# A change to a kernel

A Trainium2 kernel in raw Bass. Each change is traced through the code before it is run; then its result is given, and at the end why.

## The inputs

From the reference program:

~~~python
kernel_name = 'mk_gps_d2_gnn_r32_f79c3d'
~~~

The reference program's inputs, by name, type and shape:

~~~text
x: float32 [625, 256]
src: int32 [20000]
dst: int32 [20000]
L0_gnn_W: float32 [4, 256, 64]
L0_gnn_a_src: float32 [4, 64]
L0_gnn_a_dst: float32 [4, 64]
L0_mix_kln_weight: float32 [8, 1, 32]
L0_mix_kln_bias: float32 [8, 1, 32]
L0_mix_vln_weight: float32 [8, 1, 32]
L0_mix_vln_bias: float32 [8, 1, 32]
L0_ffn_Wr: float32 [256, 8]
L0_ffn_br: float32 [8]
L0_ffn_W1: float32 [8, 256, 256]
L0_ffn_b1: float32 [8, 256]
L0_ffn_g1: float32 [8, 256]
L0_ffn_be1: float32 [8, 256]
L0_ffn_m1: float32 [8, 256]
L0_ffn_v1: float32 [8, 256]
L0_ffn_W2: float32 [8, 256, 256]
L0_ffn_b2: float32 [8, 256]
L0_ffn_g2: float32 [8, 256]
L0_ffn_be2: float32 [8, 256]
L0_ffn_m2: float32 [8, 256]
L0_ffn_v2: float32 [8, 256]
L0_ffn_Wo: float32 [8, 256, 256]
L0_ffn_bo: float32 [8, 256]
L1_gnn_W1: float32 [256, 512]
L1_gnn_b1: float32 [512]
L1_gnn_W2: float32 [512, 512]
L1_gnn_b2: float32 [512]
L1_gnn_W3: float32 [512, 512]
L1_gnn_b3: float32 [512]
L1_gnn_Wfc: float32 [512, 256]
L1_gnn_bfc: float32 [256]
L1_mix_Wq: float32 [256, 8, 256]
L1_mix_bq: float32 [8, 256]
L1_mix_Wk: float32 [256, 8, 256]
L1_mix_bk: float32 [8, 256]
L1_mix_Wv: float32 [256, 8, 256]
L1_mix_bv: float32 [8, 256]
L1_mix_Wo: float32 [8, 256, 256]
L1_mix_bo: float32 [256]
L1_mix_proj: float32 [256, 256]
L1_mix_W1: float32 [256, 256]
L1_mix_bias1: float32 [256]
L1_mix_W2: float32 [256, 256]
L1_mix_bias2: float32 [256]
L1_mix_g1: float32 [256]
L1_mix_beta1: float32 [256]
L1_mix_g2: float32 [256]
L1_mix_beta2: float32 [256]
L1_ffn_router_w1: float32 [256, 128]
L1_ffn_router_b1: float32 [128]
L1_ffn_router_w2: float32 [128, 6]
L1_ffn_router_b2: float32 [6]
L1_ffn_expert_w1: float32 [6, 256, 256]
L1_ffn_expert_b1: float32 [6, 256]
L1_ffn_expert_w2: float32 [6, 256, 256]
L1_ffn_expert_b2: float32 [6, 256]
L1_ffn_expert_w3: float32 [6, 256, 256]
L1_ffn_expert_b3: float32 [6, 256]
~~~

## The kernel

This version passes the check below. Parts that the changes do not touch are left out, as marked.

~~~python
from contextlib import ExitStack
import numpy as np
import concourse.bass as bass
from concourse import mybir
F32 = mybir.dt.float32
F16 = mybir.dt.float16
F32R = mybir.dt.float32r
BF16 = mybir.dt.bfloat16
I32 = mybir.dt.int32
ALU = mybir.AluOpType
ACT = mybir.ActivationFunctionType
AX = mybir.AxisListType
N = 625
R = 125
T = N // R
# ... lines 16 to 43 left out
    def add(self, instruction):
        self.count += 1
        instruction.then_inc(self.sem, 1)
    def settle(self):
        self.eng.wait_ge(self.sem, self.count)
# ... lines 49 to 53 left out
    def parts(self, name, shape):
        return self.sb(name + "_hi", shape, F32R), self.sb(name + "_lo", shape, F32R)
    def ps(self, name, shape):
        return self.ctx.enter_context(self.nc.psum_tensor(f"{self.part}_{name}", shape, F32))
    def sem(self, name):
        return self.nc.alloc_semaphore(f"{self.part}_{name}")
def rows(ap):
    return ap.rearrange("(t p) d -> p t d", p=R)
def spread(ap, n):
    return ap.rearrange("(a d) -> a d", a=1).to_broadcast([n, ap.shape[0]])
def halves(ap):
    return ap.rearrange("p (c n) -> p c n", c=2)
def rest(engine, parts, whole, at=()):
    hi, lo = parts
    at = at or slice(None)
    return engine.tensor_tensor(lo[at], whole[at], hi[at].bitcast(F32), ALU.subtract)
def product(pe, nc, outs, blocks, left, right, left_low=(), right_low=(), more=False):
    for n, (i, j) in enumerate(PASSES):
        if n == 1 and left_low:
            pe.wait_ge(*left_low)
        if n == 2 and right_low:
            pe.wait_ge(*right_low)
        for k in range(blocks):
            for to, at in outs:
                mm = nc.tensor.matmul(to, left(i, k), right(j, k)[:, at], start=n == 0 and k == 0,
                                      stop=n == 2 and k == blocks - 1 and not more)
# ... lines 80 to 92 stand in the diff
        nc.vector.tensor_scalar(dst[:, t, :], src[:, t, :], w.mv[:, t, 0:1], w.rstd[:, t:t + 1],
                                ALU.subtract, ALU.mult).then_inc(done, 1)
def normalize(nc, own, w, nth, src, dst, done):
    moments(nc, own, w, src)
    standardize(nc, own, w, nth, src, dst, done)
def deviation(nc, own, w, nth, eps):
    own.eng.wait_ge(w.var_ready, nth + 1)
    own.add(nc.gpsimd.tensor_single_scalar(w.rstd[:], w.mv[:, :, 1], eps, ALU.add))
    own.settle()
    nc.gpsimd.tensor_tensor(w.rstd[:], w.rstd[:], w.minus_half[:], ALU.pow).then_inc(w.rstd_ready, 1)
def count_edges_and_mix(nc, inp, g):
    with ExitStack() as ctx:
        a = Scope(nc, ctx, "count")
        dst_i, src_i = a.sb("dst_i", [EP, CHUNKS], I32), a.sb("src_i", [EP, CHUNKS], I32)
        dst_f, src_f = a.sb("dst_f", [EP, CHUNKS]), a.sb("src_f", [EP, CHUNKS])
        in_high, field, column = (a.sb(n, [EP, CHUNKS]) for n in ("in_high", "field", "column"))
        neg_field, neg_column = a.sb("neg_field", [EP, CHUNKS]), a.sb("neg_column", [EP, CHUNKS])
        node_no = a.sb("node_no", [EP, N + 1], F16)
        away = a.sb("away", [EP, len(SCALAR_HOT), LO + 1], F16)
        hot_dst = a.sb("hot_dst", [EP, GROUP, N + 1], BF16)
        hot_src = a.sb("hot_src", [EP, GROUP, LO + 1], BF16)
        packed = a.sb("packed", [R, 2, T, LO], I32)
        total = a.sb("total", [R, T, N], I32)
        total_lo, total_hi = total[:, :, 0:LO], total[:, :, LO:N]
        low, high = a.sb("low", [R, T, LO], I32), a.sb("high", [R, T, LO], I32)
        w_gat = a.sb("w_gat", [P, KB, GH, GO])
# ... lines 119 to 134 left out
        xn_ready, xt_mm, xt_ready, h_mm, h_ready = (a.sem(n) for n in ("xn_ready", "xt_mm", "xt_ready", "h_mm", "h_ready"))
# ... lines 136 to 140 left out
        def _(sp):
            sp.dma_start(dst_i[:], inp["dst"].rearrange("(p c) -> p c", p=EP)).then_inc(edges_in, 16)
            sp.dma_start(src_i[:], inp["src"].rearrange("(p c) -> p c", p=EP)).then_inc(edges_in, 16)
# ... lines 144 to 151 left out
        def _(pool_eng):
            own = Own(pool_eng, pool)
# ... lines 154 to 156 left out
            pool_eng.wait_ge(consts, 2)
# ... lines 158 to 164 left out
            def add_counts(n):
                pool_eng.wait_ge(decoded, n + 1)
                if n >= 2:
                    pool_eng.wait_ge(summed, n - 1)
# ... lines 169 to 172 left out
            deviation(nc, own, g, 0, 1e-5)
            pool_eng.wait_ge(xn_ready, T)
            nc.gpsimd.tensor_tensor(g.x1[:], g.x[:], g.xn[:], ALU.add).then_inc(base, 1)
            pool_eng.wait_ge(sq_ready, 1)
# ... lines 177 to 181 left out
            pool_eng.wait_ge(dn_ready, 1)
            pool_eng.wait_ge(mix_in, 64)
# ... lines 184 to 192 left out
        def _(dve):
# ... lines 194 to 205 left out
            def one_hots(group, i, last=False, src=True):
# ... lines 207 to 213 left out
                if src:
# ... lines 215 to 217 left out
            def one_hot_group(group):
                one_hots(group, 0)
                with dve.Fori(0, (GROUP - 2) // UNROLL) as i:
                    for j in range(UNROLL):
                        one_hots(group, i * UNROLL + (j + 1), src=j not in SCALAR_HOT)
# ... lines 223 to 232 left out
            normalize(nc, own, g, 0, g.x, g.xn, xn_ready)
            one_hot_group(1)
            decode(0)
            dve.wait_ge(xn_ready, T)
            heads = g.xn[:].rearrange("p t (h o) -> p t h o", o=MO)
# ... lines 238 to 264 left out
            for t in range(T):
                dve.wait_ge(out_mm, min(t // 2 * 2 + 2, T))
                nc.vector.tensor_tensor(g.x1[:, t], g.x1[:, t], aux[t // 2][0:R, (t % 2) * D:(t % 2 + 1) * D], ALU.add)
# ... lines 268 to 329 left out
        def _(pe):
# ... lines 331 to 360 left out
            pe.wait_ge(xn_ready, T)
            pe.wait_ge(consts, 3)
            for t in range(T):
                for k in range(KB):
                    bank, at = (aux[2 * k], t * R) if t < 4 else (aux[1], k * R)
                    mm = nc.tensor.transpose(bank[:, at:at + R], g.xn[:, t, k * P:(k + 1) * P], g.ident[0:R, 0:R])
# ... lines 367 to 390 left out
def attend(nc, inp, g):
    with ExitStack() as ctx:
# ... lines 393 to 422 left out
        def _(pool_eng):
            own = Own(pool_eng, pool)
            nc.gpsimd.tensor_single_scalar(src_leak[:], g.score_src[:], LEAK, ALU.mult).then_inc(leaked, 1)
            for i in range(3):
                nc.gpsimd.memset(diag[:, i, N:NF], 0.0)
            for n, (kind, h) in enumerate(ORDER):
                if kind != SRC:
                    pool_eng.wait_ge(level_ready, h + 1)
                if n >= 3:
                    pool_eng.wait_ge(row_mm, n - 2)
                score = (g.score_src, above, below)[kind]
                nc.gpsimd.tensor_tensor(diag[:, n % 3, 0:N].rearrange("p (t j) -> p t j", t=T),
                                        g.ident[0:R, 0:R].unsqueeze(1).to_broadcast([R, T, R]),
                                        score[:, :, h:h + 1].to_broadcast([R, T, R]), ALU.mult).then_inc(diag_made, 1)
            own.add(nc.gpsimd.memset(exponent[:], -0.5))
            pool_eng.wait_ge(par_ready, 1)
            bias, scale, shift, mean, var = (g.affine[:, :, i] for i in range(len(BATCH_NORM)))
            own.add(nc.gpsimd.tensor_single_scalar(var, var, 1e-3, ALU.add))
            own.add(nc.gpsimd.tensor_tensor(bias, bias, mean, ALU.subtract))
            own.settle()
            own.add(nc.gpsimd.tensor_tensor(var, var, exponent[:], ALU.pow))
            own.settle()
            own.add(nc.gpsimd.tensor_tensor(scale, scale, var, ALU.mult))
            own.settle()
            own.add(nc.gpsimd.tensor_tensor(bias, bias, scale, ALU.mult))
            own.settle()
            nc.gpsimd.tensor_tensor(bias, bias, shift, ALU.add)
            pool_eng.wait_ge(degrees, T)
# ... lines 451 to 456 stand in the diff
                for s in range(T):
                    if s >= 3:
                        pe.wait_ge(copied, s - 2)
                    for t in range(T):
                        to = TURN[s % 3][0:R, t // 4, (t % 4) * R:(t % 4 + 1) * R]
                        mm = nc.tensor.transpose(to, g.edges[:, t, s * R:(s + 1) * R], g.ident[0:R, 0:R])
                    mm.then_inc(turned, 1)
            def row(kind, h):
                n = ORDER.index((kind, h))
                pe.wait_ge(diag_made, n + 1)
                if kind == SRC:
                    if h:
                        pe.wait_ge(maxed, T * h)
                elif h == 0:
                    pe.wait_ge(copied, T)
                else:
                    pe.wait_ge(above_used if kind == ABOVE else below_used, T * h)
                for c in range(2):
                    mm = nc.tensor.matmul(slot[kind][0:R, c, 0:CH], g.ones[0:R, 0:R], diag[:, n % 3, c * CH:(c + 1) * CH],
                                          start=True, stop=True)
                mm.then_inc(row_mm, 1)
            def aggregate(h):
                if h == GH - 1:
                    pe.wait_ge(maxed, T * GH)
                elif h:
# ... lines 482 to 554 left out
        def _(dve):
# ... lines 556 to 580 left out
                    dve.wait_ge(below_used, T * h + s + 1)
                    b = h % 2
                    own.add(nc.vector.tensor_tensor(e_pos[:, b, s], e_pos[:, b, s], e_neg[:, b, s], ALU.max))
                    own.settle()
                    nc.vector.scalar_tensor_tensor(e_pos[:, b, s], e_pos[:, b, s], 1.0, g.edgesT[:, s], ALU.min, ALU.mult).then_inc(weights, 1)
            def finish(h):
                dve.wait_ge(back_mm, h + 1)
                b = h % 2
                sums = SUMS[h][0:R, 0, 0:T * (GO + 1)].rearrange("p (t o) -> p t o", t=T)
                own.add(nc.vector.tensor_single_scalar(den[:, b], sums[:, :, GO], 1e-9, ALU.max))
                own.settle()
                own.add(nc.vector.reciprocal(den[:, b], den[:, b]))
                own.settle()
                nc.vector.tensor_tensor(agg[:, b], sums[:, :, 0:GO], den[:, b].unsqueeze(2).to_broadcast([R, T, GO]), ALU.mult).then_inc(agg_used, 1)
                dve.wait_ge(agg_used, h + 1)
                to = g.x1[:, :, h * GO:(h + 1) * GO]
                own.add(nc.vector.scalar_tensor_tensor(to, agg[:, b], 0.0, to, ALU.max, ALU.add))
            levels(0)
            levels(1)
            weigh(0)
            levels(2)
            weigh(1)
            finish(0)
            levels(3)
            weigh(2)
            finish(1)
# ... lines 607 to 612 stand in the diff
        self.xn, self.x1 = a.sb("xn", [R, T, D]), a.sb("x1", [R, T, D])
        self.xT = a.sb("xT", [P, KB, NF])
        self.edges = a.sb("edges", [R, T, NF])
        self.deg = a.sb("deg", [R, T])
        self.affine = a.sb("affine", [P, 2, len(BATCH_NORM), KB * E0])
        self.stats, self.mv = a.sb("stats", [R, T, 6]), a.sb("mv", [R, T, 2])
        self.rstd, self.minus_half = a.sb("rstd", [R, T]), a.sb("minus_half", [R, T])
        self.var_ready, self.rstd_ready = a.sem("var_ready"), a.sem("rstd_ready")
def share_attention(g, a):
    g.x = a.sb("x", [R, T, D])
    g.edgesT = a.sb("edgesT", [R, T, NF])
    g.h = a.sb("h", [R, T, GH, GO + 1])
    g.score_src, g.score_dst = a.sb("score_src", [R, T, GH]), a.sb("score_dst", [R, T, GH])
def share_layer1(g, a):
    g.xn_parts = a.parts("xn", [R, T, D])
    g.adj = a.parts("adj", [R, T, NF])
    g.att = a.sb("att", [R, T, D])
def run_experts(nc, inp, g, layer, nth):
    pre = f"L{layer}_ffn_"
    top2 = layer == 1
    names = ("expert_w1", "expert_w2", "expert_w3") if top2 else ("W1", "W2", "Wo")
    W = [inp[pre + n] for n in names]
    E = W[0].shape[0]
    PAIRS = E // 2
    BANKS = (T + 1) // 2
    with ExitStack() as ctx:
# ... lines 639 to 644 left out
        gate_w = a.sb("gate_w", [P, KB, P if top2 else E])
# ... lines 646 to 658 left out
        rt = [a.ps(f"rt{i}", [P, BANK]) for i in range(BANKS)]
        aux = a.ps("aux", [P, BANK])
        par_in, gate_in, w_in = a.sem("par_in"), a.sem("gate_in"), [a.sem(f"w_in{s}") for s in range(2)]
        xn_ready, xt_mm, xt_ready, xt_hi = (a.sem(n) for n in ("xn_ready", "xt_mm", "xt_ready", "xt_hi"))
# ... lines 663 to 666 left out
        fm_done, fm_free, rt_done, rt_free = (a.sem(n) for n in ("fm_done", "fm_free", "rt_done", "rt_free"))
        w_hi, w_lo, hid_hi, hid_lo, xt_lo, pads = (a.sem(n) for n in ("w_hi", "w_lo", "hid_hi", "hid_lo", "xt_lo", "pads"))
# ... lines 669 to 671 left out
        def _(sp):
            def load(e, s):
                for m in range(3):
                    sp.dma_start(raw[s][m][:], W[m][e].rearrange("(k p) h -> p k h", p=P)).then_inc(w_in[s], 16)
            load(0, 0)
            if top2:
                for m in range(2):
                    sp.dma_start(par[:, m], inp[pre + f"expert_b{m + 1}"]).then_inc(par_in, 16)
                sp.dma_start(gate_w[:], inp[pre + "router_w1"].rearrange("(k p) h -> p k h", p=P)).then_inc(gate_in, 16)
                sp.dma_start(gate_w2[:], inp[pre + "router_w2"]).then_inc(gate_in, 16)
                sp.dma_start(gate_b1[:], inp[pre + "router_b1"].rearrange("(p a) -> p a", a=1)).then_inc(gate_in, 16)
                sp.dma_start(gate_b[:], spread(inp[pre + "router_b2"], R)).then_inc(gate_in, 16)
                sp.dma_start(b3[:], inp[pre + "expert_b3"]).then_inc(gate_in, 16)
            else:
                sp.dma_start(gate_w[:], inp[pre + "Wr"].rearrange("(k p) e -> p k e", p=P)).then_inc(gate_in, 16)
                sp.dma_start(gate_b[:], spread(inp[pre + "br"], R)).then_inc(gate_in, 16)
                sp.dma_start(b3[:], inp[pre + "bo"]).then_inc(gate_in, 16)
            load(1, 1)
            with sp.Fori(0, PAIRS - 1) as i:
                for s in range(2):
                    for m in range(3):
                        sp.wait_ge(w_lo, i * 6 + (3 * s + m + 1))
                        sp.dma_start(raw[s][m][:], W[m][bass.ds(i * 2 + (2 + s), 1)].rearrange("e (k p) h -> p (e k) h", p=P)).then_inc(w_in[s], 16)
        GATE_IN = 80 if top2 else 48
        @block.gpsimd
        def _(pool_eng):
# ... lines 698 to 704 stand in the diff
            for k in range(KB):
                pool_eng.wait_ge(xt_lo, k + 1)
                nc.gpsimd.tensor_tensor(g.xT[:, k], xT_parts[0][:, k].bitcast(F32), xT_parts[1][:, k].bitcast(F32), ALU.add).then_inc(xt_ready, 1)
            if top2:
                nc.gpsimd.iota(order[:], [[-1, E]], base=E, channel_multiplier=0,
                               allow_small_or_imprecise_dtypes=True).then_inc(order_ready, 1)
            def split_weights(e, s):
                for m in range(3):
                    pool_eng.wait_ge(w_hi, e * 3 + (m + 1))
                    rest(nc.gpsimd, w[s][m], raw[s][m]).then_inc(w_lo, 1)
            split_weights(1, 1)
# ... lines 716 to 725 stand in the diff
                    ins = nc.vector.tensor_tensor(xT_parts[1][:, k, at], fm[k][:, c, 0:at.stop - at.start],
                                                  xT_parts[0][:, k, at].bitcast(F32), ALU.subtract)
                ins.then_inc(xt_lo, 1)
            def split_weights(e, s, m, first=False):
                if not first:
                    dve.wait_ge(*((fm_done, e * 4 + (2 * m - 6)) if m < 2 else (rt_done, e * BANKS - BANKS)))
                dve.wait_ge(w_in[s], (e - s) * 24 + 48 if not first else 48)
                nc.vector.tensor_copy(w[s][m][0][:], raw[s][m][:]).then_inc(w_hi, 1)
            def hidden_rest(e, m):
                for k in range(KB):
                    dve.wait_ge(fm_free, e * 4 + (2 * m + k + 1))
                    rest(nc.vector, hid_parts[m], hid[m], (slice(None), k)).then_inc(hid_lo, 1)
            hidden_rest(0, 0)
            for m in range(3):
                split_weights(1, 1, m, first=True)
            dve.wait_ge(gate_in, GATE_IN)
            dve.wait_ge(logit_mm, 1)
            own.add(nc.vector.tensor_tensor(logit[:], aux[0:R, 0:T * E].rearrange("p (t e) -> p t e", t=T),
                                            gate_b[:].unsqueeze(1).to_broadcast([R, T, E]), ALU.add))
            own.settle()
            own.add(nc.vector.tensor_reduce(big[:], logit[:], AX.X, ALU.max))
            own.settle()
            nc.vector.tensor_tensor(logit[:], logit[:], big[:].unsqueeze(2).to_broadcast([R, T, E]), ALU.subtract).then_inc(shifted, 1)
            dve.wait_ge(exped, 1)
            own.add(nc.vector.tensor_reduce(sums[:], prob[:], AX.X, ALU.add))
# ... lines 751 to 755 left out
            def make_gates(source):
                for b in range(BANKS):
                    at = slice(2 * b, min(2 * b + 2, T))
                    nc.vector.tensor_tensor(gate[:, at], source[:, at], sums[:, at].unsqueeze(2).to_broadcast([R, at.stop - at.start, E]),
                                            ALU.mult).then_inc(rt_free, 1)
            if not top2:
# ... lines 762 to 771 left out
                    own.settle()
                    own.add(nc.vector.tensor_reduce(big[:], cand[:], AX.X, ALU.max))
                    own.settle()
                    own.add(nc.vector.tensor_tensor(one[:], cand[:], over_experts(big), ALU.is_equal))
                    own.settle()
                dve.wait_ge(order_ready, 1)
                pick(one1, best)
                own.add(nc.vector.scalar_tensor_tensor(prob[:], one1[:], -2.0, prob[:], ALU.mult, ALU.add))
                own.settle()
                pick(one2, second)
                nc.vector.tensor_tensor(second[:], second[:], best[:], ALU.subtract).then_inc(shifted, 1)
                dve.wait_ge(exped, 2)
                own.add(nc.vector.tensor_single_scalar(sums[:], second[:], 1.0, ALU.add))
                own.settle()
                own.add(nc.vector.reciprocal(sums[:], sums[:]))
                own.add(nc.vector.tensor_tensor(one2[:], one2[:], over_experts(second), ALU.mult))
                own.settle()
                own.add(nc.vector.tensor_tensor(one1[:], one1[:], one2[:], ALU.add))
                own.settle()
                make_gates(one1)
            def add_expert(e, first_use=0):
                for b in range(BANKS):
                    dve.wait_ge(rt_done, e * BANKS + (first_use + b + 1))
                    dve.wait_ge(rt_free, e * BANKS + (first_use + b + 1))
                    for t in range(2 * b, min(2 * b + 2, T)):
                        at = t % 2 * D
# ... lines 798 to 803 stand in the diff
                    split_weights(e + 2, s, 0)
                if not last:
                    hidden_rest(e + 1, 0)
                if more:
                    split_weights(e + 2, s, 1)
                if last:
                    for b in range(BANKS):
                        n = min(2, T - 2 * b)
                        dve.wait_ge(rt_done, e * BANKS + b + 1)
                        dve.wait_ge(rt_free, e * BANKS + b + 1)
                        to = g.x1[:, 2 * b:2 * b + n]
                        nc.vector.tensor_tensor(to, to, rt[b][0:R, 0:n * D].rearrange("p (t d) -> p t d", t=n), ALU.add).then_inc(rt_free, 1)
                add_expert(e, BANKS if last else 0)
                if more:
                    split_weights(e + 2, s, 2)
            with dve.Fori(0, PAIRS - 1) as i:
                expert(i * 2, 0)
# ... lines 821 to 826 stand in the diff
                act.wait_ge(par_mm, 1)
                nc.scalar.copy(par_col[:].rearrange("p m e -> p (m e)"), rt[0][:, 0:2 * KB * E]).then_inc(par_ready, 1)
            act.wait_ge(w_in[0], 48)
            for m in range(3):
                nc.scalar.copy(w[0][m][0][:], raw[0][m][:]).then_inc(w_hi, 1)
            for k in range(KB):
                act.wait_ge(xt_mm, k + 1)
                nc.scalar.copy(xT_parts[0][:, k, 0:4 * R], fm[k][:, 0, 0:4 * R])
                nc.scalar.copy(xT_parts[0][:, k, 4 * R:N], fm[k][:, 1, 0:R]).then_inc(xt_hi, 1)
            if top2:
                act.wait_ge(par_ready, 1)
            def unload(e, m):
                for k in range(KB):
                    act.wait_ge(fm_done, e * 4 + (2 * m + k + 1))
                    at = bass.ds(e + k * E, 1)
                    bias, scale = (par_col[:, m, at], 1.0) if top2 else (g.affine[:, m, 0, at], g.affine[:, m, 1, at])
                    for to, done in ((hid_parts[m][0], hid_hi), (hid[m], fm_free)):
                        nc.scalar.activation(halves(to[:, k]), fm[k][:, :, 0:CH], ACT.Relu,
                                             bias=bias, scale=scale).then_inc(done, 1)
            unload(0, 0)
            act.wait_ge(gate_in, GATE_IN)
            if top2:
                act.wait_ge(rh_mm, 1)
                for c in range(2):
                    ins = nc.scalar.activation(rh[:, c * CH:(c + 1) * CH], rt[c][:, 0:CH], ACT.Relu, bias=gate_b1[:])
                ins.then_inc(rh_ready, 1)
            act.wait_ge(shifted, 1)
            nc.scalar.activation(prob[:], logit[:], ACT.Exp).then_inc(exped, 1)
            if top2:
# ... lines 856 to 868 left out
        def _(pe):
            if top2:
# ... lines 871 to 876 left out
            for k in range(KB):
                for t in range(T):
                    pe.wait_ge(xn_ready, t + 1)
                    mm = nc.tensor.transpose(fm[k][:, t // 4, t % 4 * R:(t % 4 + 1) * R], g.xn[:, t, k * P:(k + 1) * P], g.ident[0:R, 0:R])
                mm.then_inc(xt_mm, 1)
            def hidden(e, m, s, first=False):
                src, src_lo = (xT_parts, xt_lo) if m == 0 else (hid_parts[0], hid_lo)
                for f in range(KB):
# ... lines 885 to 887 left out
                    if not first:
                        pe.wait_ge(fm_free, e * 4 + (2 * m + f - 1))
                    for n, (i, j) in enumerate(PASSES):
                        if f == 0 and n == 0:
                            pe.wait_ge(w_hi, e * 3 + (m + 1))
                        elif f == 0 and i:
                            pe.wait_ge(w_lo, e * 3 + (m + 1))
                        for k in range(KB):
                            if f == 0 and m == 1 and n == 0:
                                pe.wait_ge(hid_hi, e * 4 + (k + 1))
                            elif f == 0 and j:
                                pe.wait_ge(src_lo, e * 4 + (k + 1) if m else k + 1)
                            for c in range(2):
                                mm = nc.tensor.matmul(fm[f][:, c, 0:CH], w[s][m][i][:, k, f * P:(f + 1) * P], src[j][:, k, c * CH:(c + 1) * CH],
                                                      start=n == 0 and k == 0, stop=n == 2 and k == KB - 1)
                    mm.then_inc(fm_done, 1)
            def last_layer(e, s, first_use=0):
                pe.wait_ge(hid_lo, e * 4 + 4)
                pe.wait_ge(w_lo, e * 3 + 3)
                for t in range(T):
                    b, at = t // 2, t % 2 * D
                    if t % 2 == 0:
                        pe.wait_ge(rt_free, e * BANKS + (first_use + b + 1))
                    for n, (i, j) in enumerate(PASSES):
                        for k in range(KB):
                            mm = nc.tensor.matmul(rt[b][0:R, at:at + D], hid_parts[1][j][:, k, t * R:(t + 1) * R], w[s][2][i][:, k],
                                                  start=n == 0 and k == 0, stop=n == 2 and k == KB - 1)
                    if t % 2 or t == T - 1:
                        mm.then_inc(rt_done, 1)
            hidden(0, 0, 0, first=True)
            pe.wait_ge(gate_in, GATE_IN)
            pe.wait_ge(xt_ready, KB)
            if top2:
                pe.wait_ge(par_ready, 1)
                for k in range(KB):
                    for c in range(2):
                        mm = nc.tensor.matmul(rt[c][:, 0:CH], gate_w[:, k], g.xT[:, k, c * CH:(c + 1) * CH], start=k == 0, stop=k == KB - 1)
                mm.then_inc(rh_mm, 1)
                pe.wait_ge(rh_ready, 1)
                for t in range(T):
                    mm = nc.tensor.matmul(aux[0:R, t * E:(t + 1) * E], rh[:, t * R:(t + 1) * R], gate_w2[:], start=True, stop=True)
            else:
                for t in range(T):
                    for k in range(KB):
                        mm = nc.tensor.matmul(aux[0:R, t * E:(t + 1) * E], g.xT[:, k, t * R:(t + 1) * R], gate_w[:, k], start=k == 0, stop=k == KB - 1)
            mm.then_inc(logit_mm, 1)
            def pair(e):
                hidden(e, 1, 0)
                hidden(e + 1, 0, 1)
                last_layer(e, 0)
                hidden(e + 1, 1, 1)
                hidden(e + 2, 0, 0)
                last_layer(e + 1, 1)
            with pe.Fori(0, PAIRS - 1) as i:
                pair(i * 2)
            for t in range(4):
                mm = nc.tensor.transpose(aux[0:E, t * R:(t + 1) * R], gate[:, t], g.ident[0:R, 0:R])
            mm.then_inc(gt_mm, 1)
# ... lines 946 to 952 left out
            for t in range(T):
                if t % 2 == 0:
                    pe.wait_ge(rt_free, (E - 1) * BANKS + t // 2 + 1)
# ... lines 956 to 958 left out
            last_layer(E - 1, 1, BANKS)
def run_heads(nc, inp, g, nth):
# ... lines 961 to 968 left out
    with ExitStack() as ctx:
# ... lines 970 to 983 left out
        exp_k, exp_q = g.xn, g.xT
# ... lines 985 to 996 left out
        (xn_ready, xt_mm, xt_hi, xt_lo, consts, proj_mm, proj_hi, proj_lo, hb_mm, hb_ready, fm_done, fm_free, squared, qk_lo,
         summed, aux_done, sqk_ready, uk_done, uk_exp, pk_ready, pq_ready, px_done, px_hi, px_lo, kvt_done,
         kvt_whole, kvt_hi, kvt_lo, z_ready, z_bias_ready, q_sum_ready, kvo_done, kvo_hi, kvo_lo, out_done, out_free, rec_ready, vec, pool, diag_ready, dinv_mm,
         loops_added, adj_ready, adj_hi) = (a.sem(n) for n in (
             "xn_ready", "xt_mm", "xt_hi", "xt_lo", "consts", "proj_mm", "proj_hi", "proj_lo", "hb_mm", "hb_ready",
# ... lines 1002 to 1006 left out
        def _(sp):
            def load(h, m):
                if m == WO:
                    src = inp["L1_mix_Wo"][bass.ds(h, 1)].rearrange("a (k p) d -> p (a k) d", p=P)
                else:
                    src = inp["L1_mix_" + ("Wq", "Wk", "Wv")[m]][:, bass.ds(h, 1)].rearrange("(k p) a m -> p k (a m)", p=P)
                sp.dma_start(raw[m][:], src).then_inc(w_in[m], 16)
            load(0, WK)
            load(0, WQ)
            sp.dma_start(proj[:], inp["L1_mix_proj"].rearrange("(k p) d -> p k d", p=P)).then_inc(proj_in, 16)
            for i, n in enumerate(("bq", "bk", "bv")):
                sp.dma_start(hb[:, i], inp["L1_mix_" + n]).then_inc(bias_in, 16)
            sp.dma_start(bo[:], spread(inp["L1_mix_bo"], R)).then_inc(bias_in, 16)
            load(0, WV)
            load(0, WO)
            with sp.Fori(0, H - 1) as h:
                for m in (WK, WQ, WV, WO):
                    sp.wait_ge(w_lo[m], h + 1)
                    load(h + 1, m)
        @block.gpsimd
        def _(pool_eng):
            own = Own(pool_eng, pool)
            nc.gpsimd.memset(dinv_diag[:, N:NF], 0.0).then_inc(consts, 1)
            nc.gpsimd.memset(minus[:], -0.5).then_inc(consts, 1)
            nc.gpsimd.memset(minus_all[:].bitcast(F32), -0.5).then_inc(consts, 1)
            nc.gpsimd.memset(ones_all[:].bitcast(F32), 1.0).then_inc(consts, 1)
            for part in range(2):
                nc.gpsimd.memset(xT[part][:, :, N:NF].bitcast(F32), 0.0).then_inc(consts, 1)
                nc.gpsimd.memset(kvo[part][:, :, D + 1:ROW].bitcast(F32), 0.0).then_inc(consts, 1)
# ... lines 1036 to 1042 stand in the diff
            def qk_low(h, what, f):
                pool_eng.wait_ge(fm_free, h * 6 + (2 * what + f + 1))
                parts, whole = ((kT_parts, kT), (qT_parts, qT))[what]
                rest(nc.gpsimd, parts, whole, (slice(None), f)).then_inc(qk_lo, 1)
            def next_head(h):
                weights_low(h, WK)
                weights_low(h, WQ)
                weights_low(h, WV)
                qk_low(h, 0, 0)
                qk_low(h, 0, 1)
                weights_low(h, WO)
                qk_low(h, 1, 0)
                qk_low(h, 1, 1)
            weights_low(0, WK)
            weights_low(0, WQ)
            for what in range(2):
                for f in range(KB):
                    qk_low(0, what, f)
            weights_low(0, WV)
            weights_low(0, WO)
            with pool_eng.Fori(0, H - 1) as h:
                next_head(h + 1)
            for t in range(T):
                pool_eng.wait_ge(adj_hi, t + 1)
                rest(nc.gpsimd, g.adj, g.edges, (slice(None), t))
# ... lines 1068 to 1074 stand in the diff
                                    g.deg[:].unsqueeze(2).to_broadcast([R, T, R]), ALU.mult).then_inc(diag_ready, 1)
            for k in range(KB):
                dve.wait_ge(xt_hi, k + 1)
                for c, at in ((0, slice(0, 4 * R)), (1, slice(4 * R, N))):
                    ins = nc.vector.tensor_tensor(xT[1][:, k, at], fm[k][:, c, 0:at.stop - at.start], xT[0][:, k, at].bitcast(F32), ALU.subtract)
                ins.then_inc(xt_lo, 1)
            dve.wait_ge(proj_hi, 1)
            nc.vector.tensor_tensor(projT[1][:].rearrange("p k m -> p (k m)"), rt[0][:],
                                    projT[0][:].rearrange("p k m -> p (k m)").bitcast(F32), ALU.subtract).then_inc(proj_lo, 1)
            dve.wait_ge(dinv_mm, 1)
            for c in range(2):
                nc.vector.tensor_copy(dinv_row[:, c * CH:(c + 1) * CH], rt[1 + c][0:R, 0:CH]).then_inc(dinv_mm, 1)
            def sum_squares(h, what):
                dve.wait_ge(squared, h * 4 + (2 * what + 2))
                sq, to = (k_sq, k_sum) if what == 0 else (q_sq, q_sum)
                nc.vector.tensor_tensor(to[:], sq[:, 0], sq[:, 1], ALU.add).then_inc(summed, 1)
                if what:
                    dve.wait_ge(summed, h * 2 + 2)
                    nc.vector.tensor_copy(q_sum_parts[0][:], q_sum[:]).then_inc(q_sum_ready, 1)
                    dve.wait_ge(q_sum_ready, h * 2 + 1)
                    rest(nc.vector, q_sum_parts, q_sum).then_inc(q_sum_ready, 1)
            sum_squares(0, 0)
            dve.wait_ge(bias_in, 64)
            dve.wait_ge(xn_ready, T)
            for t in range(T):
                nc.vector.tensor_tensor(g.att[:, t], g.xn[:, t], bo[:], ALU.add).then_inc(out_free, 1)
            own.add(nc.vector.tensor_copy(g.xn_parts[0][:], g.xn[:]))
            sum_squares(0, 1)
            own.settle()
            own.add(rest(nc.vector, g.xn_parts, g.xn))
# ... lines 1105 to 1231 left out
        def _(pe):
# ... lines 1233 to 1243 left out
            for k in range(KB):
                for t in range(T):
                    pe.wait_ge(xn_ready, t + 1)
                    mm = nc.tensor.transpose(fm[k][:, t // 4, t % 4 * R:(t % 4 + 1) * R], g.xn[:, t, k * P:(k + 1) * P], g.ident[0:R, 0:R])
# ... lines 1248 to 1332 left out
def convolve(nc, inp, g, nth):
# ... lines 1334 to 1337 left out
    with ExitStack() as ctx:
# ... lines 1339 to 1346 left out
        nrm, attT, ffT = g.xn, a.sb("attT", [P, KB, NF]), a.sb("ffT", [P, KB, NF])
# ... lines 1348 to 1358 left out
        (zeros, w_hi, w_lo, agg_hi, h3_whole_ready, norm_done, att_ready, at_mm, at_ready, ff_mm,
         row_mm, row_added, row_hi, row_lo, vec, pool) = (a.sem(n) for n in (
             "zeros", "w_hi", "w_lo", "agg_hi", "h3_whole_ready", "norm_done", "att_ready", "at_mm",
             "at_ready", "ff_mm", "row_mm", "row_added", "row_hi", "row_lo", "vec", "pool"))
        block = ctx.enter_context(nc.Block())
        @block.sync
        def _(sp):
            def load(i):
                sp.dma_start(raw[i], inp["L1_gnn_" + ("W1", "W2", "W3", "Wfc")[i]].rearrange("(k p) d -> p k d", p=P)).then_inc(w_in[i], 16)
            load(0)
            for i in range(2):
                sp.dma_start(bg[:, i], spread(inp[f"L1_gnn_b{i + 1}"], R)).then_inc(bias_in, 16)
            sp.dma_start(bg3[:], inp["L1_gnn_b3"].rearrange("(k p) -> p k", p=P), allow_slow_non_contiguous=True).then_inc(bias_in, 16)
            load(1)
            for i, n in enumerate(("mix_g1", "mix_beta1", "mix_bias2", "mix_g2", "mix_beta2", "gnn_bfc")):
                sp.dma_start(vecs[:, i], spread(inp["L1_" + n], R)).then_inc(ff_in, 16)
            sp.dma_start(b_ff[:], inp["L1_mix_bias1"].rearrange("(k p) -> p k", p=P), allow_slow_non_contiguous=True).then_inc(ff_in, 16)
            for i in range(2):
                sp.dma_start(w_ff[i][:], inp[f"L1_mix_W{i + 1}"].rearrange("(k p) d -> p k d", p=P)).then_inc(ff_in, 16)
            sp.wait_ge(w_lo, 1)
            load(3)
            sp.wait_ge(w_lo, 2)
            load(2)
        FF_IN, BIAS_IN = 16 * 9, 16 * 3
        @block.gpsimd
        def _(pool_eng):
            own = Own(pool_eng, pool)
            nc.gpsimd.memset(attT[:, :, N:NF], 0.0).then_inc(zeros, 1)
            for i in range(4):
                pool_eng.wait_ge(w_hi, i + 1)
                nc.gpsimd.tensor_tensor(wg[i][1][:], raw[i], wg[i][0][:].bitcast(F32), ALU.subtract).then_inc(w_lo, 1)
# ... lines 1390 to 1395 stand in the diff
            def agg_low(first, f):
                dve.wait_ge(agg_hi, (first if first < FF else first - KB) + f + 1)
                u = first + f
                nc.vector.tensor_tensor(halves(aggT[1][:, f]), fm[u % 2][:, :, 0:CH], halves(aggT[0][:, f].bitcast(F32)),
                                        ALU.subtract).then_inc(fm_free[u % 2], 1)
            def hidden_rows(layer):
                def low(t):
                    v = T * layer + t
                    dve.wait_ge(row_hi, v + 1)
                    nc.vector.scalar_tensor_tensor(hid[1][:, t], row[:, v % 2], 0.0, hid[0][:, t].bitcast(F32),
                                                   ALU.max, ALU.subtract).then_inc(row_lo, 1)
                for t in range(T):
                    v = T * layer + t
                    dve.wait_ge(row_mm, v + 1)
                    if v >= 2:
                        dve.wait_ge(row_lo, v - 1)
                    nc.vector.tensor_tensor(row[:, v % 2], rt[v % 3][0:R, 0:DH], bg[:, layer], ALU.add).then_inc(row_added, 1)
                    if t:
                        low(t - 1)
                low(T - 1)
            def everywhere(i):
                return vecs[:, i].unsqueeze(1).to_broadcast([R, T, D])
            def affine(n, scale, shift, out, done):
                dve.wait_ge(norm_done, T * (n + 1))
                own.add(nc.vector.tensor_tensor(nrm[:], nrm[:], everywhere(scale), ALU.mult))
                own.settle()
# ... lines 1422 to 1427 left out
            moments(nc, own, g, g.att)
            agg_low(AGG1, 1)
            standardize(nc, own, g, nth, g.att, nrm, norm_done)
# ... lines 1431 to 1434 left out
            own.add(nc.vector.tensor_tensor(g.x1[:], g.x1[:], everywhere(5), ALU.add))
            hidden_rows(1)
            dve.wait_ge(at_ready, 3)
            own.add(nc.vector.tensor_tensor(g.att[:], g.att[:], everywhere(2), ALU.add))
            own.settle()
            for f in range(HB):
                agg_low(AGG2, f)
            for b in range(3):
                n = min(2, T - 2 * b)
                dve.wait_ge(ff_mm, b + 1)
                to = g.att[:, 2 * b:2 * b + n]
                nc.vector.tensor_tensor(to, to, aux[0:R, 0:n * D].rearrange("p (t d) -> p t d", t=n), ALU.add).then_inc(att_ready, 1)
            def h3_low(f):
                u = H3 + f
                dve.wait_ge(fm_free[u % 2], u // 2 + 1)
                nc.vector.tensor_tensor(h3T[1][:, f], h3_whole[:, f % 2], h3T[0][:, f].bitcast(F32), ALU.subtract).then_inc(row_lo, 1)
            dve.wait_ge(att_ready, 4)
            moments(nc, own, g, g.att)
            h3_low(0)
            standardize(nc, own, g, nth + 1, g.att, nrm, norm_done)
            h3_low(1)
            affine(1, 3, 4, nrm, att_ready)
            h3_low(2)
            dve.wait_ge(att_ready, 5)
            own.add(nc.vector.tensor_tensor(g.x1[:], g.x1[:], nrm[:], ALU.add))
            h3_low(3)
            own.settle()
            for t in range(T):
# ... lines 1463 to 1468 stand in the diff
                act.wait_ge(w_in[i], 16)
                nc.scalar.copy(wg[i][0][:], raw[i]).then_inc(w_hi, 1)
            def agg_high(first, f):
                u = first + f
                act.wait_ge(fm_done, u + 1)
                nc.scalar.copy(halves(aggT[0][:, f]), fm[u % 2][:, :, 0:CH]).then_inc(agg_hi, 1)
            def hidden_high(layer):
                for t in range(T):
                    v = T * layer + t
                    act.wait_ge(row_added, v + 1)
                    nc.scalar.activation(hid[0][:, t], row[:, v % 2], ACT.Relu).then_inc(row_hi, 1)
            agg_high(AGG0, 0)
            weights_high(0)
            agg_high(AGG0, 1)
            weights_high(1)
            hidden_high(0)
            for f in range(HB):
                agg_high(AGG1, f)
            for n in range(3):
                act.wait_ge(at_mm, n + 1)
                if n < 2:
                    nc.scalar.copy(attT[:, n, 0:4 * R], aux[:, 0:4 * R]).then_inc(at_ready, 1)
                else:
                    nc.scalar.copy(attT[:, :, 4 * R:N], aux[:, 0:KB * R].rearrange("p (k j) -> p k j", k=KB)).then_inc(at_ready, 1)
            weights_high(2)
# ... lines 1494 to 1511 left out
        def _(pe):
# ... lines 1513 to 1516 left out
            def spread_edges(first, n, src, src_low=()):
                for f in range(n):
                    outs = next_fm(first + f)
                    product(pe, nc, outs, T, lambda i, t: src[i][:, t, f * P:(f + 1) * P], lambda j, t: g.adj[j][:, t],
                            left_low=src_low).then_inc(fm_done, 1)
            def to_rows(layer, blocks, src, w, cols):
                for t in range(T):
                    v = T * layer + t
                    if v >= 3:
                        pe.wait_ge(row_added, v - 2)
                    product(pe, nc, [(rt[v % 3][0:R, 0:cols], slice(0, cols))], blocks,
                            lambda i, k: src[i][:, k, t * R:(t + 1) * R], lambda j, k: w[j][:, k]).then_inc(row_mm, 1)
# ... lines 1529 to 1573 left out
def store(nc, g, out):
    with ExitStack() as ctx:
# ... lines 1576 to 1579 left out
        def _(sp):
            sp.dma_start(rows(out), g.x1[:]).then_inc(stored, 16)
# ... lines 1582 to 1597 left out
def kernel(**inputs):
# ... lines 1599 to 1602 left out
    for name, value in inputs.items():
        value = np.ascontiguousarray(value)
        arrays[f"in_{name}"] = value
        inp[name] = nc.dram_tensor(f"in_{name}", value.shape, mybir.dt.from_np(value.dtype), kind="ExternalInput").ap()
# ... lines 1607 to 1609 left out
~~~

## The check

Each version is built for the chip and then run in the instruction-level simulator with its race detector on. The run must end, and the outputs must be finite and agree with the reference within bounds. A version can fail by a data race, a semaphore race, a deadlock, NaN or inf, wrong values, a read of memory that it has not written, or a refusal by the build. The simulator fills memory that was never written with NaN and refuses most reads of bytes that still belong to an earlier tile.

## Change 1, to the kernel above

~~~diff
--- before.py
+++ after.py
@@ -80,13 +80,17 @@
     return mm
 def both_halves(bank_pair):
     return [(bank_pair[:, c, 0:CH], slice(c * CH, (c + 1) * CH)) for c in range(2)]
-def moments(nc, own, w, src):
-    for t in range(T):
-        own.add(nc.vector.bn_stats(w.stats[:, t, :], src[:, t, :]))
+def tile_moments(nc, own, w, src, t):
+    own.add(nc.vector.bn_stats(w.stats[:, t, :], src[:, t, :]))
+def all_moments(nc, own, w):
     own.settle()
     for t in range(T):
         ins = nc.vector.bn_aggr(w.mv[:, t, :], w.stats[:, t, :])
     ins.then_inc(w.var_ready, 1)
+def moments(nc, own, w, src):
+    for t in range(T):
+        tile_moments(nc, own, w, src, t)
+    all_moments(nc, own, w)
 def standardize(nc, own, w, nth, src, dst, done):
     own.eng.wait_ge(w.rstd_ready, nth + 1)
     for t in range(T):
@@ -451,6 +455,7 @@
             nc.gpsimd.tensor_single_scalar(g.deg[:], g.deg[:], 1.0, ALU.add).then_inc(degrees, 1)
             pool_eng.wait_ge(degrees, T + 1)
             nc.gpsimd.tensor_tensor(g.deg[:], g.deg[:], g.minus_half[:], ALU.pow)
+            deviation(nc, own, g, 1, 1e-5)
         @block.tensor
         def _(pe):
             def turn_edges():
@@ -607,6 +612,8 @@
             weigh(3)
             finish(2)
             finish(3)
+            own.settle()
+            moments(nc, own, g, g.x1)
 class Shared:
     def __init__(self, a):
         self.ident, self.ones = a.sb("ident", [P, P]), a.sb("ones", [P, P])
@@ -698,7 +705,6 @@
             own = Own(pool_eng, pool)
             for part in range(2):
                 nc.gpsimd.memset(xT_parts[part][:, :, N:NF].bitcast(F32), 0.0).then_inc(pads, 1)
-            deviation(nc, own, g, nth, 1e-5)
             for m in range(3):
                 pool_eng.wait_ge(w_hi, m + 1)
                 rest(nc.gpsimd, w[0][m], raw[0][m]).then_inc(w_lo, 1)
@@ -716,10 +722,12 @@
             with pool_eng.Fori(0, PAIRS - 1) as i:
                 split_weights(i * 2 + 2, 0)
                 split_weights(i * 2 + 3, 1)
+            if not top2:
+                deviation(nc, own, g, nth + 1, 1e-5)
         @block.vector
         def _(dve):
             own = Own(dve, vec)
-            normalize(nc, own, g, nth, g.x1, g.xn, xn_ready)
+            standardize(nc, own, g, nth, g.x1, g.xn, xn_ready)
             for k in range(KB):
                 dve.wait_ge(xt_hi, k + 1)
                 for c, at in ((0, slice(0, 4 * R)), (1, slice(4 * R, N))):
@@ -798,6 +806,10 @@
                         ins = nc.vector.scalar_tensor_tensor(g.x1[:, t], rt[b][0:R, at:at + D], gate[:, t, bass.ds(e, 1)], g.x1[:, t],
                                                              ALU.mult, ALU.add)
                     ins.then_inc(rt_free, 1)
+                    if first_use and not top2:
+                        dve.wait_ge(rt_free, (E + 1) * BANKS + b + 1)
+                        for t in range(2 * b, min(2 * b + 2, T)):
+                            tile_moments(nc, own, g, g.x1, t)
             def expert(e, s, more=True, last=False):
                 hidden_rest(e, 1)
                 if more:
@@ -821,6 +833,8 @@
                 expert(i * 2 + 1, 1)
             expert(E - 2, 0, more=False)
             expert(E - 1, 1, more=False, last=True)
+            if not top2:
+                all_moments(nc, own, g)
         @block.scalar
         def _(act):
             if top2:
@@ -1036,7 +1050,6 @@
             for t in range(T):
                 at = slice(t * R, (t + 1) * R)
                 nc.gpsimd.tensor_tensor(g.edges[:, t, at], g.edges[:, t, at], g.ident[0:R, 0:R], ALU.add).then_inc(loops_added, 1)
-            deviation(nc, own, g, nth, 1e-5)
             def weights_low(h, m):
                 pool_eng.wait_ge(w_hi[m], h + 1)
                 rest(nc.gpsimd, wgt[m], raw[m]).then_inc(w_lo[m], 1)
@@ -1068,7 +1081,7 @@
         @block.vector
         def _(dve):
             own = Own(dve, vec)
-            normalize(nc, own, g, nth, g.x1, g.xn, xn_ready)
+            standardize(nc, own, g, nth, g.x1, g.xn, xn_ready)
             dve.wait_ge(consts, 8)
             nc.vector.tensor_tensor(dinv_diag[:, 0:N].rearrange("p (t j) -> p t j", t=T),
                                     g.ident[0:R, 0:R].unsqueeze(1).to_broadcast([R, T, R]),
@@ -1390,6 +1403,7 @@
                 if i == 1:
                     deviation(nc, own, g, nth, 1e-6)
             deviation(nc, own, g, nth + 1, 1e-6)
+            deviation(nc, own, g, nth + 2, 1e-5)
         @block.vector
         def _(dve):
             own = Own(dve, vec)
@@ -1463,6 +1477,9 @@
                 v = 2 * T + t
                 dve.wait_ge(row_mm, v + 1)
                 nc.vector.tensor_tensor(g.x1[:, t], g.x1[:, t], rt[v % 3][0:R, 0:D], ALU.add).then_inc(row_added, 1)
+                dve.wait_ge(row_added, v + 1)
+                tile_moments(nc, own, g, g.x1, t)
+            all_moments(nc, own, g)
         @block.scalar
         def _(act):
             def weights_high(i):
~~~

### Trace

1. Hunks in order.
 - `moments` is split into `tile_moments` (one `bn_stats` into `w.stats[:, t, :]`) and `all_moments` (settle, T `bn_aggr` into `w.mv`, one increment of `var_ready`). `moments` calls both.
 - attend, Pool: adds `deviation(nc, own, g, 1, 1e-5)` at the tail (`g.mv`, `g.rstd`, `var_ready`, `rstd_ready`).
 - attend, DVE: adds `own.settle()` and `moments(nc, own, g, g.x1)`.
 - run_experts, Pool: the leading `deviation` goes; a trailing `deviation(nth + 1)` is added when `not top2`.
 - run_experts, DVE: `normalize` becomes `standardize`; `add_expert` gains a wait on `rt_free` and `tile_moments` under `first_use and not top2`; `all_moments` at the end when `not top2`.
 - run_heads: Pool loses `deviation`; DVE `normalize` becomes `standardize`.
 - convolve: Pool gains `deviation(nth + 2, 1e-5)`; the DVE's last loop gains a wait on `row_added` and `tile_moments`, then `all_moments`.

2. Does the split alter `moments`? The order is still T `bn_stats`, `own.settle()`, T `bn_aggr`, increment on the last. The expansion is the same, so the callers in count and convolve are unchanged.

3. Do the `var_ready` and `rstd_ready` numbers still match? `deviation(nth)` waits `var_ready >= nth + 1`, and `standardize(nth)` waits `rstd_ready >= nth + 1`.
 - Count uses 0: var 1, rstd 1.
 - attend makes var 2; its deviation 1 waits 2 and raises rstd to 2.
 - Experts with layer 0 and nth = 1 wait rstd 2. The tail makes var 3, and deviation nth+1 = 2 waits 3 and raises rstd to 3.
 - Heads with nth = 2 wait 3.
 - Convolve with nth = 3 makes var 4 and 5 with deviations 3 and 4, then the tail makes var 6, and deviation 5 waits 6.
 - Experts with layer 1 and nth = 5 wait rstd 6; no deviation and no moments follow.

 The nth values are passed in `gps_two_layers`, which is left out. They fit the old scheme, in which each norm used the next number (count 0, experts 1, heads 2, convolve 3 and 4, experts 5). The eps values move with them: 1e-5 for experts, heads and experts, and 1e-6 kept for convolve's own two.

4. attend, DVE. Are all writes of `g.x1` finished before `bn_stats` reads? `finish(h)` writes `g.x1[:, :, h*GO:(h+1)*GO]` through `own.add(nc.vector.scalar_tensor_tensor(to, ...))`. The Trainium skill's Vector page warns that a same-engine read after write needs a semaphore. The new `own.settle()` waits for the whole `own.count`, the write of `finish(3)` included. That settle closes it. The `bn_stats` to `bn_aggr` edge has the settle inside `all_moments`.

5. attend, Pool. The preceding instruction writes `g.deg` without an increment; deviation does not touch `g.deg`. It reads `g.mv` after `var_ready >= 2`, adds eps into `g.rstd`, settles on Pool's own count and applies `pow`. `own` exists in that function, and `g.minus_half` is already read by the deg line. Could Pool block something by waiting? It is Pool's last work, and after `finish(3)` the DVE waits only on its own semaphore. No cycle. Operands are SBUF, so Pool is legal.

6. run_experts start. `standardize` reads `g.x1`, `g.mv` and `g.rstd`. For layer 0 all three were finished in attend, with `rstd_ready` waited for. Did the removed block carry another order? Its Pool wait on `var_ready` guarded only rstd. Pool's next lines wait on `w_hi` for `rest(nc.gpsimd, w[0][m], raw[0][m])`, so nothing else leaned on it. Pool's `own` now has no use in layer 1, which is harmless. Does x1 change between? attend's last x1 write precedes its moments, and the first printed write in experts is `add_expert`, after `standardize`. Nothing printed lies between.

7. The `rt_free` constant, with BANKS = (5+1)//2 = 3. `make_gates` adds 3. `add_expert` for e = 0..E-2 adds 3(E-1), total 3E. The `last` bias loop adds 3, total 3(E+1). The last `add_expert` raises it to 3(E+1)+b+1 at bank b. The wait is `(E + 1) * BANKS + b + 1`: exactly that bank's increment. Cross-check on PE: `last_layer(E-1, 1, BANKS)` waits 3(E-1)+3+b+1 = 3E+b+1, which is the bias increment of bank b. The two counts agree.
 For b = 0, t = 0 and 1 are written and `ins` is t = 1; VectorE's queue is strict FIFO by the PSUM page, so the later increment stands for both, the same relation the later `add_expert` waits use. For b = 2, only t = 4. So `bn_stats` reads t = 0,1 then 2,3 then 4, and T slots of `stats` are written before aggregation.

8. Is x1 final at that point? In the last expert the bias addition runs first, then `add_expert`, and no later line of the DVE writes x1 (`more=False`). Yes. The increment is on a DVE instruction already issued, so the wait cannot hang.

9. `own.count` and the loop: would an `own.add` inside `dve.Fori` desynchronise the Python count? `expert(i * 2, 0)` calls `hidden_rest`, `split_weights` and `add_expert` with first_use 0; none uses `own`. The new `tile_moments` sits under `first_use`, nonzero only in the last, unrolled expert. So the five adds are counted once each, and `all_moments` settles to the true total.

10. Hazards over shared statistics in experts layer 0. `mv` is overwritten by `bn_aggr` after `standardize` read it. `xn_ready` feeds the PE transposes, then `xt_mm`, `xt_hi`, and DVE's wait on `xt_hi`, so the reads are done. `rstd` is rewritten by Pool only after `var_ready >= 3`, raised by DVE later still. Closed. Deadlock: Pool reaches the deviation only after all `split_weights`, and DVE needs no later Pool work.

11. run_heads. `standardize(nth = 2)` reads mv and rstd from experts; layer 0's all_moments and Pool deviation produced them. The following lines wait `consts` 8, not touched. Pool's `weights_low` waits `w_hi[m]` itself. Only statistics ordering was removed.

12. convolve tail. For t = 0, v = 2T = 10: wait `row_mm` 11, add into `g.x1[:, 0]`, `row_added` becomes 11 (10 came from the two `hidden_rows`), wait 11, `bn_stats`. For t = 2: 13. For t = 4: 15. The wait meets its own increment. PE's `to_rows` waits `row_added >= v - 2`, at most 12, met without anything new. The preceding `own.settle()` covers `g.x1 += nrm`.
 `stats` was last read by `bn_aggr` of nth+1. That raised var_ready, Pool answered with rstd, and `standardize` waited for it, so overwriting `stats` is ordered. `mv` was last read by `standardize(nth + 1)`, and `affine(1, ...)` waits `norm_done` T*2. Pool's third deviation writes `rstd` after `var_ready` 6, which follows those same reads and its own earlier `pow`. Closed.

13. Experts layer 1 then reads the x1 that convolve finished; the loop is the last printed x1 write there. Sizes: no allocation grows and every `bn_stats` has the shape it had. PSUM: the new instructions touch none.

14. Weighing. Numbers, waits, counts and operands close. The riskiest new access is `tile_moments` in the last `add_expert`, closed by `dve.wait_ge(rt_free, (E + 1) * BANKS + b + 1)`, matching the hand count. The remaining doubt is the unprinted nth values in `gps_two_layers`. The forecast is a pass.

Verdict before the run: it passes the check (chance of passing: 92 in 100).

### Result

The version failed with a data race.

~~~text
RaceCondition: Single-core race (core 0)
READ(ffn0_xT_hi) without proper synchronization with prior op WRITE(ffn0_xT_hi) which is Pool instruction #59, but this READ is only synchronized with Pool instructions through #58.
Prior Instruction I-5107 :  PL Memset out=[dt.float32@ffn0_xT_hi_set+625:[[1256, 128], [628, 2], [1, 3]]] mode=Const constant=0  update:S[ffn0_pads]++1
Current Instruction I-5116 :  PL TensorTensor wait:S[ffn0_xt_lo]>=1 out=[dt.float32@g_xT_set:[[1256, 128], [1, 628]]] in=[dt.float32@ffn0_xT_hi_set:[[1256, 128], [1, 628]], dt.float32@ffn0_xT_lo_set:[[1256, 128], [1, 628]]] op=AluOpType.add  update:S[ffn0_xt_ready]++1
~~~

## Trying a fix

The message pairs two Pool instructions: the memset of `xT_parts[0][:, :, N:NF]` (#59, raising `ffn0_pads`) and the `tensor_tensor` into `g.xT`, which reads all 628 columns after `xt_lo >= 1`. The `xt_lo` chain runs through normalisation, transposes and columns 0 to 624, so it never proves the pad write. The removed leading `deviation` did: its first `own.add` instruction followed both memsets, and `own.settle()` waited for it. Without that settle, Pool is known complete only through #58. Pool must now wait for both pad memsets, each adding 1 to `pads`, before its first whole-width read. A wait for 2 there covers hi and lo, in both layers. In heads, Pool's printed `rest` of `g.edges` waits on `adj_hi`, which likely follows `loops_added`; no equal slip is printed.

~~~diff
--- before.py
+++ after.py
@@ -709,4 +709,5 @@
                 pool_eng.wait_ge(w_hi, m + 1)
                 rest(nc.gpsimd, w[0][m], raw[0][m]).then_inc(w_lo, 1)
+            pool_eng.wait_ge(pads, 2)
             for k in range(KB):
                 pool_eng.wait_ge(xt_lo, k + 1)
~~~

Both memsets stand before the new wait on the same engine, so the count of 2 is reached without help and no cycle arises. The wait orders the hi and lo pads before both additions into `g.xT`. It would fall short only if a left-out instruction also raised `pads`. A second ordering that the removed heads `deviation` supplied could still appear, though its printed accesses look ordered. The remaining statistics counts agree, so a pass is likely. Chance of passing: 86 in 100.

The patched version failed with a data race.

~~~text
RaceCondition: Single-core race (core 0)
READ(ffn0_xT_hi) without proper synchronization with prior op WRITE(ffn0_xT_hi) which is Pool instruction #59, but this READ is only synchronized with Pool instructions through #58.
Prior Instruction I-5107 :  PL Memset out=[dt.float32@ffn0_xT_hi_set+625:[[1256, 128], [628, 2], [1, 3]]] mode=Const constant=0  update:S[ffn0_pads]++1
Current Instruction I-5596 :  PE Matmult out=[dt.float32@ffn0_fm0_set+512:[[1024, 128], [1, 314]]] in=[dt.float32r@ffn0_xT_hi_set+314:[[1256, 128], [1, 314]], dt.float32r@ffn0_w0_0_hi_set:[[512, 128], [1, 128]]] start_tensor_calc=True stop_tensor_calc=False tile_size=(128, 128) tile_position=(0, 0) 
~~~

### A second try, on top of the first

The first fault is gone: Pool's whole-width read now passes. A second reader of the same pads, which it hid, shows. The PE matmul takes columns 314 to 627 of `ffn0_xT_hi`, so it reads the pad from column 625, but knows Pool only through #58. Before the change, Pool's settle in `deviation` followed both memsets, then `pow` raised `rstd_ready`, `standardize` waited on it, and `xn_ready` carried the order to PE. The moved deviation cut that chain. DVE must wait for `pads` 2 before `standardize`, so that `xn_ready` carries it again. In heads the removed deviation likewise followed eight `consts` increments and T `loops_added` increments. DVE's wait for `consts` 8 now stands after `standardize`, and no wait for `loops_added` is printed. Both waits belong before it.

~~~diff
--- before.py
+++ after.py
@@ -729,4 +729,5 @@
         def _(dve):
             own = Own(dve, vec)
+            dve.wait_ge(pads, 2)
             standardize(nc, own, g, nth, g.x1, g.xn, xn_ready)
             for k in range(KB):
@@ -1083,6 +1084,7 @@
         def _(dve):
             own = Own(dve, vec)
+            dve.wait_ge(consts, 8)
+            dve.wait_ge(loops_added, T)
             standardize(nc, own, g, nth, g.x1, g.xn, xn_ready)
-            dve.wait_ge(consts, 8)
             nc.vector.tensor_tensor(dinv_diag[:, 0:N].rearrange("p (t j) -> p t j", t=T),
                                     g.ident[0:R, 0:R].unsqueeze(1).to_broadcast([R, T, R]),
~~~

PE waits on `xn_ready` before its transposes, so every later matmul follows both pad memsets. In heads the same semaphore again carries the constant fills and the diagonal additions to its waiters. Pool makes all these increments from its opening lines, with no printed wait on DVE before them, so a deadlock is unlikely. The statistics stay where the change put them. What remains is some order in the left-out lines that the old deviations supplied otherwise. Chance of passing: 90 in 100.

The patched version passed the check.

The pass confirms that both pad reads are ordered; it was not run on a chip. It cures the fault but adds order: with `pads` waited for before `standardize`, `xt_lo` also carries it, so Pool's first wait looks spare. The heads hunk, partly a guess at left-out readers, is unproven alone. `standardize` again waits for Pool's opening work. The second try's "DVE must wait for `pads` 2" was too strong: a wait on `pads` by PE before its first `hidden` would order PE's reads too. The first try's "It would fall short only if a left-out instruction also raised `pads`" was false: the printed `hidden` reads the same pads on PE, which that wait does not order.

## Why change 1 failed

The rule, from the messages: a read by another engine needs a chain of waits that covers the write, and Pool's own read needs a covering wait or an explicit drain, since program order does not suffice. In layer 0 the `rstd_ready` that `standardize` waits for is now raised in attend, before the memsets, so nothing built on `xn_ready` or `xt_lo` covers them.

In the passing kernel `deviation` protected both readers: Pool itself by its settle, and PE by the increment issued after it.

For Pool's pair both operands start at partition 0, so each Q7 core reads what it wrote; the Trainium skill's GPSIMD page warns of a read of partitions that a different core wrote. Harm on a chip from Pool's pair is unclear. PE's read crosses engines, where only a chain of waits or a barrier can give order.

The trace in hindsight. Step 6 went wrong: "Its Pool wait on `var_ready` guarded only rstd ... so nothing else leaned on it." It checked the removed wait and the next `w_hi` line, but not `own.settle()` inside `deviation`, nor the `rstd_ready` increment issued after the memsets. The printed code shows two `pads` increments, no printed wait on `pads`, and two full-width readers: Pool's sum into `g.xT` and PE's matmuls in `hidden`. Step 6's own finding, that `standardize` now uses attend's `rstd_ready`, already showed that this wait no longer followed the memsets. Step 10 followed `xn_ready` only for the statistics, and no step asked what it had carried about the memsets. Step 14's "Numbers, waits, counts and operands close" carries the error of step 6 on.

Step 11 repeats the shortcut for heads with "Only statistics ordering was removed": it named DVE's wait for `consts` 8, which counts that part's eight memsets, but followed no reader on another engine. The patched version moves that wait and adds one on `loops_added`; no run showed a fault in heads. The counts in steps 3, 7 and 12 hold on recount.

To carry over. When a block that settles an engine's own semaphore or signals another engine is moved, list every earlier write on that engine it had ordered, and trace each reader's waits back to see whether any still follows that write.
